# A change to a kernel

A Trainium2 kernel in Tile. Each change is traced through the code before it is run; then its result is given, and at the end why.

## The inputs

The reference program's inputs, by name, type and shape:

~~~text
L0_attn_x: float32 [1, 2048, 512]
L0_attn_w_qkv: float32 [1536, 512]
L0_attn_b_qkv: float32 [1536]
L0_attn_w_out: float32 [512, 512]
L0_attn_b_out: float32 [512]
L0_ffn_gate_W_packed: int32 [4096, 256]
L0_ffn_gate_scales: float32 [4096, 16]
L0_ffn_up_W_packed: int32 [4096, 256]
L0_ffn_up_scales: float32 [4096, 16]
L0_ffn_down_W_packed: int32 [512, 2048]
L0_ffn_down_scales: float32 [512, 128]
~~~

## The kernel

This version passes the check below.

~~~python
import math
from contextlib import ExitStack
import concourse.bass as bass
import concourse.tile as tile
from concourse import mybir
from concourse.masks import make_identity
from concourse._compat import with_exitstack
F32 = mybir.dt.float32
F16 = mybir.dt.float16
BF16 = mybir.dt.bfloat16
U32 = mybir.dt.uint32
I32 = mybir.dt.int32
AF = mybir.ActivationFunctionType
ALU = mybir.AluOpType
AX = mybir.AxisListType
P = 128
S = 2048
D = 512
H = 16
HD = 32
NT = S // P
NB = S // 512
NG = 8
NPAIR = H // 2
NQ = H // 4
EPS = 1e-5
STARTS = (0, 4, 12, 24)
MASKED = -1e30
@with_exitstack
def macaron_kernel(ctx: ExitStack, tc: tile.TileContext, x, packed, scales, wqk, bqk, wv, bv, wo, bo, out):
    nc = tc.nc
    PSUM = bass.MemoryType.PSUM
    const = ctx.enter_context(tc.tile_pool(name="const", bufs=1))
    res = ctx.enter_context(tc.tile_pool(name="res", bufs=1))
    small = ctx.enter_context(tc.tile_pool(name="small", bufs=2))
    store = ctx.enter_context(tc.tile_pool(name="store", bufs=1, space=bass.MemoryType.DRAM))
    ps_one = ctx.enter_context(tc.tile_pool(name="ps_one", bufs=7, space=PSUM))
    ps_acc = ctx.enter_context(tc.tile_pool(name="ps_acc", bufs=1, space=PSUM))
    xpair = [res.tile([P, 2, D], F32, tag=f"x{t}", name=f"x{t}") for t in range(NT // 2)]
    xs = [xpair[t // 2][:, t % 2, :] for t in range(NT)]
    def load_x(tb):
        for t in range(4 * tb, 4 * tb + 4):
            nc.sync.dma_start(out=xs[t], in_=x[t * P : (t + 1) * P, :])
    load_x(0)
    ident = const.tile([P, P], F32, tag="ident", name="ident")
    make_identity(nc, ident)
    eps = const.tile([P, 1], F32, tag="eps", name="eps")
    nc.gpsimd.memset(eps, EPS)
    ones_b = const.tile([P, P], BF16, tag="ones_b", name="ones_b")
    nc.gpsimd.memset(ones_b, 1.0)
    identb = const.tile([P, P], BF16, tag="identb", name="identb")
    make_identity(nc, identb)
    mask_f = const.tile([P, P], F32, tag="mask_f", name="mask_f")
    nc.gpsimd.memset(mask_f, 0.0)
    nc.gpsimd.affine_select(
        out=mask_f, in_=mask_f, compare_op=ALU.is_ge, fill=MASKED, base=0, pattern=[[-1, P]], channel_multiplier=1
    )
    mask_b = const.tile([P, P], BF16, tag="mask_b", name="mask_b")
    nc.gpsimd.tensor_copy(mask_b, mask_f)
    def norm_steps(phase, tb, t_out, temp, on_act=False):
        nm = f"{phase}_{tb}"
        mv = small.tile([P, 4, 2], F32, tag="mv", name=f"mv_{nm}")
        rstd = small.tile([P, 4], F32, tag="rstd", name=f"rstd_{nm}")
        nbias = small.tile([P, 4], F32, tag="nbias", name=f"nbias_{nm}")
        def moments(i):
            st = small.tile([P, 6], F32, tag="st", name=f"st_{nm}_{i}")
            nc.vector.bn_stats(out=st, in_=xs[4 * tb + i])
            nc.vector.bn_aggr(out=mv[:, i, :], in_=st)
        def stats(i):
            moments(i)
            moments(i + 1)
            if i == 2:
                nc.scalar.activation(rstd, mv[:, :, 1], AF.Sqrt, bias=eps)
                nc.vector.reciprocal(rstd, rstd)
                if on_act:
                    nc.vector.scalar_tensor_tensor(nbias, mv[:, :, 0], -1.0, rstd, ALU.mult, ALU.mult)
        xn = [None] * 4
        def normalize(i):
            xn[i] = temp(f"xn_{nm}_{i}")
            if on_act:
                nc.scalar.activation(xn[i], xs[4 * tb + i], AF.Identity, bias=nbias[:, i : i + 1], scale=rstd[:, i : i + 1])
            else:
                nc.vector.tensor_scalar(
                    xn[i], xs[4 * tb + i], mv[:, i, 0:1], rstd[:, i : i + 1], ALU.subtract, ALU.mult
                )
        def transpose(i):
            xnv = xn[i].rearrange("t (jc p b) -> t jc b p", jc=2, b=2)
            pt = ps_one.tile([P, 4, P], F32, tag="one", name=f"pt_{nm}_{i}")
            for k in range(4):
                nc.tensor.transpose(pt[:, k, :], xnv[:, k // 2, k % 2, :], ident)
            nc.scalar.copy(t_out[:, :, i * P : (i + 1) * P], pt)
        steps = [lambda i=i: stats(i) for i in (0, 2)]
        for i in range(5):
            if i < 4:
                steps.append(lambda i=i: normalize(i))
            if i > 0:
                steps.append(lambda i=i: transpose(i - 1))
        return steps
    def x_transposed(phase, tb):
        return res.tile([P, 4, 512], F32, tag=f"xT{tb}", name=f"xT_{phase}_{tb}")
    kept = {}
    def ffn(phase, finish, behind, ready=()):
        with tc.tile_pool(name=f"w{phase}", bufs=1) as wp, tc.tile_pool(name=f"dq{phase}", bufs=1) as dq, tc.tile_pool(
            name=f"act{phase}", bufs=1
        ) as ap:
            def load_codes(m, g, h):
                nm = f"{phase}_{m}_{g}_{h}"
                pk = dq.tile([P, 512], I32, tag="pk", name=f"pk_{nm}", bufs=2)
                sc = dq.tile([P, 512], F32, tag="sc", name=f"sc_{nm}", bufs=2)
                if m < 2:
                    cols = slice(256 * h, 256 * h + 256)
                    nc.sync.dma_start(out=pk.rearrange("p (c n) -> p c n", c=2), in_=packed[m][g][:, :, cols])
                    for c in range(2):
                        nc.sync.dma_start(
                            out=sc[:, bass.ts(c, 256)],
                            in_=scales[m][g, c][:, cols].unsqueeze(1).to_broadcast([8, 16, 256]),
                        )
                else:
                    nc.sync.dma_start(out=pk, in_=packed[m][g][:, h, :])
                    nc.sync.dma_start(out=sc, in_=scales[m][g, h].unsqueeze(1).to_broadcast([8, 16, 512]))
                return pk, sc
            def dequant_steps(m, g, h, pk, sc, dest):
                nm = f"{phase}_{m}_{g}_{h}"
                w = pk.bitcast(U32)
                mag = dq.tile([P, 512], U32, tag="mag", name=f"mag_{nm}")
                val = dq.tile([P, 512, 2], F16, tag="val", name=f"val_{nm}")
                f16 = mag.bitcast(F16)
                v16 = val.rearrange("p n b -> p (n b)")
                v32 = v16.bitcast(U32)
                tsc, stt = nc.vector.tensor_scalar, nc.vector.scalar_tensor_tensor
                def scaled(b):
                    o, v, s = dest(b), val[:, :, b], sc
                    if m < 2:
                        v, s = [t.rearrange("p (i n) -> p i n", i=4) for t in (v, s)]
                    else:
                        v, s = [t.rearrange("p (h n) -> p h n", h=2) for t in (v, s)]
                    stt(o, v, 0.25, s, ALU.mult, ALU.mult)
                return [
                    lambda: tsc(mag, w, 9, 0x0E00, ALU.logical_shift_left, ALU.bitwise_and),
                    lambda: stt(mag, w, 21, mag, ALU.logical_shift_left, ALU.bitwise_or),
                    lambda: tsc(mag, mag, 0x0E000E00, 0x40004000, ALU.bitwise_and, ALU.bitwise_or),
                    lambda: tsc(v32, w, 12, 0x8000, ALU.logical_shift_left, ALU.bitwise_and),
                    lambda: stt(w, w, 24, v32, ALU.logical_shift_left, ALU.bitwise_or),
                    lambda: tsc(v16, f16, 2.0, -4.0, ALU.mult, ALU.add),
                    lambda: nc.vector.tensor_tensor(v16, f16, v16, ALU.min),
                    lambda: stt(v32, w, 0x80008000, v32, ALU.bitwise_and, ALU.bitwise_or),
                    lambda: scaled(0),
                    lambda: scaled(1),
                ]
            def keep(key, w):
                kept[key] = store.tile(list(w.shape), F32, tag=f"kept_{key}", name=f"kept_{key}")
                nc.sync.dma_start(out=kept[key], in_=w)
            class Rows:
                def __init__(self, g, h):
                    self.w = wp.tile([P, 2, 7, 2, P], F32, tag="w", name=f"w_{phase}_{g}_{h}", bufs=2)
                    self.g, self.h = g, h
                    self.codes = [None, None]
                    if phase == 2:
                        nc.sync.dma_start(out=self.w, in_=kept[g, h])
                def load(self, m):
                    self.codes[m] = load_codes(m, self.g, self.h)
                def steps(self, m):
                    w = self.w[:, m]
                    a11, a21, a12, a22, s3, s2, s4 = [w[:, i] for i in range(7)]
                    eng = nc.gpsimd
                    return dequant_steps(
                        m, self.g, self.h, *self.codes[m],
                        lambda b: w[:, :4, b, :],
                    ) + [
                        lambda: eng.tensor_tensor(s3, a11, a21, ALU.subtract),
                        lambda: eng.tensor_tensor(a21, a21, a22, ALU.add),
                        lambda: eng.tensor_tensor(s2, a21, a11, ALU.subtract),
                        lambda: eng.tensor_tensor(s4, a12, s2, ALU.subtract),
                    ]
                def keep(self):
                    keep((self.g, self.h), self.w)
                def factors(self, m):
                    a11, s1, a12, a22, s3, s2, s4 = [self.w[:, m, i] for i in range(7)]
                    return [None, a11, a12, s4, a22, s1, s2, s3]
            xT, xsum = {}, {}
            def token_sums(tp, eng):
                b1, b2 = xT[2 * tp], xT[2 * tp + 1]
                t = xsum[tp] = wp.tile([P, 3, 2, 512], F32, tag=f"xsum{tp}", name=f"xsum_{phase}_{tp}")
                b11, b21, b12, b22 = b1[:, 0:2, :], b1[:, 2:4, :], b2[:, 0:2, :], b2[:, 2:4, :]
                t3, t2, t4 = [t[:, i] for i in range(3)]
                return [
                    lambda: eng.tensor_tensor(t3, b22, b12, ALU.subtract),
                    lambda: eng.tensor_tensor(b12, b12, b11, ALU.subtract),
                    lambda: eng.tensor_tensor(t2, b22, b12, ALU.subtract),
                    lambda: eng.tensor_tensor(t4, b21, t2, ALU.subtract),
                ]
            def token_factors(tp):
                b1, b2, t = xT[2 * tp], xT[2 * tp + 1], xsum[tp]
                b11, b21, t1, b22 = b1[:, 0:2, :], b1[:, 2:4, :], b2[:, 0:2, :], b2[:, 2:4, :]
                t3, t2, t4 = [t[:, i] for i in range(3)]
                return [None, b11, b21, b22, t4, t1, t2, t3]
            background = []
            def pump(n):
                for _ in range(min(n, len(background))):
                    background.pop(0)()
            def product(ps, a, b):
                for j in range(2):
                    nc.tensor.matmul(ps, lhsT=a[:, j, :], rhs=b[:, j, :], start=(j == 0), stop=(j == 1))
            stt, tt = nc.vector.scalar_tensor_tensor, nc.vector.tensor_tensor
            ORDER = (1, 2, 6, 7, 5, 4, 3)
            def slot(g, rows, tp, sums, fill, rate):
                b = token_factors(tp)
                inter = [
                    ap.tile(
                        [P, 2, 512], F32, tag=f"i{rows.h}_{tb}" if rows.h == 0 else f"i1_{tb % 2}",
                        name=f"inter_{phase}_{g}_{rows.h}_{tb}",
                    )
                    for tb in (2 * tp, 2 * tp + 1)
                ]
                gate = {}
                def gelu(cell, c):
                    nc.scalar.activation(c, c, AF.Gelu_apprx_tanh)
                    gate[cell] = c
                def gated(cell, c):
                    tt(inter[cell % 10 - 1][:, cell // 10 - 1, :], gate[cell], c, ALU.mult)
                for m, done in ((0, gelu), (1, gated)):
                    a = rows.factors(m)
                    nm = f"{phase}_{g}_{rows.h}_{tp}"
                    names = ("pg", "pu")
                    def temp(k, bufs=2):
                        return ap.tile([P, 512], F32, tag=k, name=f"{k}_{m}_{nm}", bufs=bufs)
                    for i in ORDER:
                        ps = ps_one.tile([P, 512], F32, tag="one", name=f"{names[m]}{i}_{nm}")
                        product(ps, a[i], b[i])
                        if i == 1:
                            u2 = temp("u2", 1)
                            nc.scalar.copy(u2, ps)
                        elif i == 2:
                            c11 = temp("c11")
                            tt(c11, ps, u2, ALU.add)
                            done(11, c11)
                        elif i == 6:
                            tt(u2, ps, u2, ALU.add)
                        elif i == 7:
                            u3 = temp("u3")
                            tt(u3, ps, u2, ALU.add)
                        elif i == 5:
                            u4 = temp("u4")
                            nc.scalar.copy(u4, ps)
                            c22 = temp("c22")
                            tt(c22, ps, u3, ALU.add)
                            nc.gpsimd.tensor_tensor(u4, u4, u2, ALU.add)
                            done(22, c22)
                        elif i == 4:
                            tt(u3, ps, u3, ALU.add)
                            done(21, u3)
                        else:
                            tt(u4, ps, u4, ALU.add)
                            done(12, u4)
                        pump(rate)
                        if sums:
                            sums.pop(0)()
                        if fill:
                            fill.pop(0)()
                return inter
            def down_pieces(g, tp, wd, inter):
                (i0a, i0b), (i1a, i1b) = inter
                s = ap.tile([P, 3, 2, 512], F32, tag="s", name=f"s_{phase}_{g}_{tp}")
                s3, s2, s4 = [s[:, i] for i in range(3)]
                eng, parts = (nc.gpsimd, 2) if phase == 1 else (nc.vector, 1)
                sums = []
                for q in range(parts):
                    cols = bass.ts(q, 512 // parts)
                    a11, a21, a12, a22, d3, d2, d4 = [t[:, :, cols] for t in (i0a, i0b, i1a, i1b, s3, s2, s4)]
                    sums += [
                        lambda o=d3, x=a11, y=a21: eng.tensor_tensor(o, x, y, ALU.subtract),
                        lambda o=a21, x=a21, y=a22: eng.tensor_tensor(o, x, y, ALU.add),
                        lambda o=d2, x=a21, y=a11: eng.tensor_tensor(o, x, y, ALU.subtract),
                        lambda o=d4, x=a12, y=d2: eng.tensor_tensor(o, x, y, ALU.subtract),
                    ]
                a = [None, i0a, i1a, s4, i1b, i0b, s2, s3]
                b11, t1, b21, b22, t3, t2, t4 = [wd[:, i] for i in range(7)]
                b = [None, b11, b21, b22, t4, t1, t2, t3]
                u = {}
                def piece(i, q):
                    nm = f"{phase}_{g}_{tp}_{q}"
                    ps = ps_one.tile([P, 2, 256], F32, tag="one", name=f"po{i}_{nm}")
                    for j in range(2):
                        for k in range(2):
                            nc.tensor.matmul(
                                ps[:, j, :], lhsT=a[i][:, k, bass.ts(2 * q + j, P)], rhs=b[i][:, k, :],
                                start=(k == 0), stop=(k == 1),
                            )
                    x1, x2 = xpair[4 * tp + q], xpair[4 * tp + 2 + q]
                    x11, x12, x21, x22 = [x_[:, :, h : h + 256] for x_ in (x1, x2) for h in (0, 256)]
                    def from_bank(dst, other):
                        stt(dst, ps, 0.5, other, ALU.mult, ALU.add)
                    def add(dst, other):
                        nc.gpsimd.tensor_tensor(dst, dst, other, ALU.add)
                    def copied(key, bufs):
                        u[key, q] = ap.tile([P, 2, 256], F32, tag=f"d{key}", name=f"d{key}_{nm}", bufs=bufs)
                        nc.scalar.mul(u[key, q], ps, 0.5)
                    if i == 1:
                        copied(2, 2)
                    elif i == 2:
                        from_bank(x11, x11)
                        add(x11, u[2, q])
                    elif i == 4:
                        from_bank(x21, x21)
                    elif i == 6:
                        from_bank(u[2, q], u[2, q])
                    elif i == 5:
                        copied(4, 1)
                        from_bank(x22, x22)
                        add(u[4, q], u[2, q])
                    elif i == 7:
                        from_bank(u[2, q], u[2, q])
                        add(x21, u[2, q])
                        add(x22, u[2, q])
                    else:
                        from_bank(u[4, q], u[4, q])
                        add(x12, u[4, q])
                        if g == NG - 1:
                            for t0 in (8 * tp + 2 * q, 8 * tp + 4 + 2 * q):
                                for t in (t0, t0 + 1):
                                    finish(t)
                order = [(i, q) for q in range(2) for i in (1, 2, 4)] + [(i, q) for q in range(2) for i in (6, 5, 7, 3)]
                return sums, [lambda i=i, q=q: piece(i, q) for i, q in order]
            def down_steps(wd, g):
                steps = []
                for c in range(2):
                    steps += dequant_steps(2, g, c, *load_codes(2, g, c), lambda b, c=c: wd[:, 2 * c : 2 * c + 2, b, :])
                b11, b12, b21, b22, t3, t2, t4 = [wd[:, i] for i in range(7)]
                eng = nc.gpsimd
                return steps + [
                    lambda: eng.tensor_tensor(t3, b22, b12, ALU.subtract),
                    lambda: eng.tensor_tensor(b12, b12, b11, ALU.subtract),
                    lambda: eng.tensor_tensor(t2, b22, b12, ALU.subtract),
                    lambda: eng.tensor_tensor(t4, b21, t2, ALU.subtract),
                ]
            def run(steps):
                for f in steps:
                    f()
            def normed(nm):
                return ap.tile([P, D], F32, tag="u3", name=nm, bufs=2)
            rows = Rows(0, 0)
            if phase == 1:
                rows.load(0)
                load_x(1)
                rows.load(1)
                load_x(2)
                load_x(3)
            for tb in range(NB):
                xT[tb] = ready[tb] if tb < len(ready) else x_transposed(f"f{phase}", tb)
            norms = [norm_steps(f"f{phase}", tb, xT[tb], normed) if tb >= len(ready) else [] for tb in range(NB)]
            run(norms[0])
            if phase == 1:
                run(rows.steps(0))
            run(norms[1] + token_sums(0, nc.vector))
            if phase == 1:
                run(rows.steps(1))
            background += norms[2] + norms[3] + token_sums(1, nc.gpsimd)
            fill = ([], [])
            for g in range(NG):
                second = Rows(g, 1)
                if phase == 1:
                    for m in range(2):
                        second.load(m)
                    for m in range(2):
                        background += second.steps(m)
                    rows.keep()
                first = [slot(g, rows, 0, *fill, 2 if g > 0 else 4)]
                pump(1 << 30)
                wd = wp.tile([P, 7, 2, 256], F32, tag="wd", name=f"wd_{phase}_{g}")
                if phase == 1:
                    background += down_steps(wd, g)
                    second.keep()
                else:
                    nc.sync.dma_start(out=wd, in_=kept[g])
                first.append(slot(g, rows, 1, [], [], 1))
                last = [slot(g, second, 0, [], [], 1)]
                pump(1 << 30)
                fill = down_pieces(g, 0, wd, [first[0], last[0]])
                if g + 1 < NG:
                    rows = Rows(g + 1, 0)
                    if phase == 1:
                        for m in range(2):
                            rows.load(m)
                            background += rows.steps(m)
                if phase == 1:
                    keep(g, wd)
                last.append(slot(g, second, 1, *fill, 2))
                pump(1 << 30)
                fill = down_pieces(g, 1, wd, [first[1], last[1]])
            run(fill[0])
            steps = behind(normed)
            for i, piece in enumerate(fill[1]):
                piece()
                if i > 1:
                    run(steps[:2])
                    del steps[:2]
            run(steps)
    def attention(xT, xT_f):
        with tc.tile_pool(name="aw", bufs=1) as aw, tc.tile_pool(name="qk", bufs=1) as qkp, tc.tile_pool(
            name="pp", bufs=3
        ) as pp, tc.tile_pool(name="an", bufs=2) as an:
            wqk_sb = aw.tile([P, 2, 4, P], F32, tag="wqk", name="wqk_0")
            nc.sync.dma_start(out=wqk_sb, in_=wqk[0])
            wv_sb = aw.tile([P, 4, D], F32, tag="wv", name="wv_sb")
            bv_sb = aw.tile([P, D], F32, tag="bv", name="bv_sb")
            bqk_sb = aw.tile([P, 2, NQ], F32, tag="bqk", name="bqk_sb")
            bo_sb = aw.tile([P, D], F32, tag="bo", name="bo_sb")
            wo_sb = aw.tile([P, 4, D], F32, tag="wo", name="wo_sb")
            nc.sync.dma_start(out=bqk_sb, in_=bqk)
            nc.sync.dma_start(out=wv_sb, in_=wv)
            nc.sync.dma_start(out=bv_sb, in_=bv.partition_broadcast(P))
            nc.sync.dma_start(out=wo_sb, in_=wo)
            nc.sync.dma_start(out=bo_sb, in_=bo.partition_broadcast(P))
            qT = [qkp.tile([P, S], F32, tag=f"qT{i}", name=f"qT{i}") for i in range(2)]
            kT = [qkp.tile([P, S], F32, tag=f"kT{i}", name=f"kT{i}") for i in range(2)]
            mrow = qkp.tile([P, S], BF16, tag="mrow", name="mrow")
            split = [qkp.tile([P, 4, 64], BF16, tag=f"split{i}", name=f"split{i}") for i in range(2)]
            for t in split:
                nc.gpsimd.memset(t, 0.0)
            dens = [qkp.tile([P, 512], F32, tag=f"den{i}", name=f"den{i}") for i in range(2)]
            for t in dens:
                nc.gpsimd.memset(t, 1.0)
            vaug = qkp.tile([P, NT, NPAIR // 2, 3 * HD], F32, tag="vaug", name="vaug")
            for t in range(NT):
                nc.gpsimd.memset(vaug[:, t, :, HD : 2 * HD], 1.0)
            def normed(nm):
                return an.tile([P, D], F32, tag="both", name=nm)
            norms = []
            for tb in (2, 3):
                xT.append(x_transposed("a", tb))
                norms += norm_steps("a", tb, xT[tb], normed, True)
            def project_qk(u):
                w = wqk_sb
                if u > 0:
                    w = aw.tile([P, 2, 4, P], F32, tag="wqk", name=f"wqk_{u}")
                    nc.sync.dma_start(out=w, in_=wqk[u])
                def piece(tb, j):
                    ps = ps_one.tile([P, 512], F32, tag="one", name=f"pqk_{u}_{j}_{tb}")
                    for k in range(4):
                        nc.tensor.matmul(ps, lhsT=w[:, j, k, :], rhs=xT[tb][:, k, :], start=(k == 0), stop=(k == 3))
                    bias = bqk_sb[:, j, u : u + 1]
                    if j == 0 or u == 0:
                        nc.scalar.activation((qT, kT)[j][u % 2][:, bass.ts(tb, 512)], ps, AF.Identity, bias=bias)
                    else:
                        nc.vector.tensor_scalar(kT[u % 2][:, bass.ts(tb, 512)], ps, bias, None, ALU.add)
                return [lambda tb=tb, j=j: piece(tb, j) for tb in range(NB) for j in range(2)]
            def project_v(half):
                def piece(t2):
                    ps = ps_one.tile([P, 2, 256], F32, tag="one", name=f"pv_{half}_{t2}")
                    for i in range(2):
                        t = 2 * t2 + i
                        for k in range(4):
                            nc.tensor.matmul(
                                ps[:, i, :],
                                lhsT=xT[t // 4][:, k, (t % 4) * P : (t % 4 + 1) * P],
                                rhs=wv_sb[:, k, bass.ts(half, 256)],
                                start=(k == 0),
                                stop=(k == 3),
                            )
                    for i in range(2):
                        nc.vector.tensor_tensor(
                            vaug[:, 2 * t2 + i, :, :].rearrange("p h (b d) -> p h b d", d=HD)[:, :, ::2, :],
                            ps[:, i, :].rearrange("p (h b d) -> p h b d", b=2, d=HD),
                            bv_sb[:, bass.ts(half, 256)].rearrange("p (h b d) -> p h b d", b=2, d=HD),
                            ALU.add,
                        )
                return [lambda t2=t2: piece(t2) for t2 in range(NT // 2)]
            def project_out(u):
                def piece(t):
                    po = ps_one.tile([P, 512], F32, tag="one", name=f"pp_{u}_{t}")
                    nc.tensor.matmul(
                        po, lhsT=attnT[u][:, bass.ts(t, P)], rhs=wo_sb[:, u, :], start=True, stop=True
                    )
                    nc.vector.tensor_tensor(xs[t], po, xs[t], ALU.add)
                return [lambda t=t: piece(t) for t in range(NT)]
            def quadrant(p, a):
                r = 2 * (p % 2) + a
                return slice(HD * r, HD * r + HD)
            later, divisions = [], []
            pending, avs = [], [None]
            def run_later(now):
                while later and later[0][0] <= now:
                    later.pop(0)[1]()
            def maxima(p):
                q, k = qT[(p // 2) % 2], kT[(p // 2) % 2]
                for g in range(NB):
                    parts = an.tile([P, 2, 4, g + 1], F32, tag=f"parts{g}", name=f"parts_{p}_{g}")
                    steps = [(i, kb) for i in range(4) for kb in range(g)] + [(i, g) for i in (3, 2, 1, 0)]
                    for i, kb in steps:
                        n = 512 if kb < g else (i + 1) * P
                        ps = [None, None]
                        on_pe = p == 0 and kb == g
                        def matmuls(a):
                            r = quadrant(p, a)
                            ps[a] = ps_one.tile([P, 512], F32, tag="one", name=f"pm_{p}_{g}_{i}_{kb}_{a}")
                            nc.tensor.matmul(
                                ps[a][:, :n], lhsT=q[r, bass.ts(4 * g + i, P)], rhs=k[r, kb * 512 : kb * 512 + n],
                                start=True, stop=not on_pe,
                            )
                        def mask():
                            if on_pe:
                                for a in range(2):
                                    nc.tensor.matmul(ps[a][:, n - P : n], lhsT=identb, rhs=mask_b, start=False, stop=True)
                        def rest(now):
                            for a in range(2):
                                if kb == g and not on_pe:
                                    own = ps[a][:, n - P : n]
                                    nc.vector.tensor_tensor(own, own, mask_f, ALU.add)
                                nc.vector.tensor_reduce(parts[:, a, i, kb : kb + 1], ps[a][:, :n], AX.X, ALU.max)
                            if i == 0 and kb == g:
                                finish(now)
                        def finish(now):
                            nmax = an.tile([P, 2, 4], F32, tag="nmax", name=f"nmax_{p}_{g}")
                            nc.vector.tensor_reduce(nmax, parts, AX.X, ALU.max, negate=True)
                            sp = split[g % 2]
                            left = nmax
                            for j in range(3):
                                piece = sp.rearrange("p i (a c) -> p a i c", c=HD)[:, :, :, j]
                                nc.gpsimd.tensor_copy(piece, left)
                                if j < 2:
                                    nxt = an.tile([P, 2, 4], F32, tag=f"left{j}", name=f"left{j}_{p}_{g}")
                                    nc.gpsimd.tensor_tensor(nxt, left, piece, ALU.subtract)
                                    left = nxt
                            def rows(g=g, sp=sp):
                                h = slice(64 * (p % 2), 64 * (p % 2) + 64)
                                row = ps_one.tile([P, 512], BF16, tag="one", name=f"row_{p}_{g}")
                                for b in range(4):
                                    nc.tensor.transpose(row[h, bass.ts(b, P)], sp[:, b, :], identb)
                                nc.scalar.copy(mrow[h, bass.ts(g, 512)], row[h, :])
                            later.append((now + 3, rows))
                        yield matmuls, mask, rest, kb == g
            attnT = {}
            def attend(p):
                q, k, m = qT[(p // 2) % 2], kT[(p // 2) % 2], mrow
                if p % 2 == 0:
                    attnT[p // 2] = an.tile([P, S], F32, tag="attnT", name=f"attnT_{p // 2}", bufs=3)
                dst = attnT[p // 2]
                def values(g, c, off, pt):
                    if c == 0:
                        avs[0] = ps_acc.tile([P, 512], F32, tag="acc", name=f"av_{p}_{g}")
                    av = avs[0]
                    for a in range(2):
                        nc.tensor.matmul(
                            av[64 * a : 64 * a + 64, off:],
                            lhsT=vaug[:, c, p % 4, HD * a : HD * a + 2 * HD],
                            rhs=pt[:, a, off:],
                            start=(c == 0),
                            stop=(c == 4 * g + 3),
                        )
                    if c == 4 * g + 3:
                        both = an.tile([P, 512], F32, tag="both", name=f"both_{p}_{g}")
                        nc.scalar.copy(both, av)
                        rc = dens[g % 2]
                        for a in range(2):
                            v0, d0 = (0, HD) if a == 0 else (3 * HD, 2 * HD)
                            nc.sync.dma_start(out=rc[v0 : v0 + HD, :], in_=both[d0 : d0 + HD, :])
                        def chunk(j):
                            nc.vector.reciprocal(rc[:, bass.ts(j, P)], rc[:, bass.ts(j, P)])
                            for a in range(2):
                                v = slice(3 * HD * a, 3 * HD * a + HD)
                                nc.gpsimd.tensor_tensor(
                                    dst[quadrant(p, a), bass.ts(4 * g + j, P)],
                                    both[v, bass.ts(j, P)], rc[v, bass.ts(j, P)], ALU.mult,
                                )
                        divisions.extend([lambda: None] * 2 + [lambda j=j: chunk(j) for j in range(4)])
                for g in range(NB):
                    for c in range(4 * g + 4):
                        off = max(0, c - 4 * g) * P
                        ps = [None, None]
                        def maxrows(a):
                            r = quadrant(p, a)
                            ps[a] = ps_one.tile([P, 512], F32, tag="one", name=f"ps_{p}_{g}_{c}_{a}")
                            nc.tensor.matmul(
                                ps[a][:, off:],
                                lhsT=ones_b[r.start : r.start + 3, :],
                                rhs=m[r.start : r.start + 3, g * 512 + off : (g + 1) * 512],
                                start=True, stop=False,
                            )
                        def matmuls(a):
                            r = quadrant(p, a)
                            nc.tensor.matmul(
                                ps[a][:, off:],
                                lhsT=k[r, bass.ts(c, P)],
                                rhs=q[r, g * 512 + off : (g + 1) * 512],
                                start=False, stop=True,
                            )
                        def rest():
                            pt = pp.tile([P, 2, 512], F32, tag="pt", name=f"pt_{p}_{g}_{c}")
                            scale = 1.0 / math.sqrt(HD)
                            plain = off
                            if c >= 4 * g:
                                plain = off + P
                                own = pt[:, :, off:plain]
                                for a in range(2):
                                    nc.scalar.copy(own[:, a], ps[a][:, off:plain])
                                nc.gpsimd.affine_select(
                                    out=own, in_=own, compare_op=ALU.is_ge, fill=MASKED, base=0,
                                    pattern=[[0, 2], [1, P]], channel_multiplier=-1,
                                )
                            if plain < 512:
                                for a in range(2):
                                    nc.scalar.activation(pt[:, a, plain:], ps[a][:, plain:], AF.Exp, scale=scale)
                            if plain > off:
                                nc.scalar.activation(own, own, AF.Exp, scale=scale)
                            pending.append(lambda args=(g, c, off, pt): values(*args))
                            if len(pending) > 2:
                                pending.pop(0)()
                        yield maxrows, matmuls, rest, c >= 4 * g
            now = 0
            def spread(*lists):
                out = [[] for _ in range(NB)]
                for pieces in lists:
                    n = len(pieces) // NB
                    for g in range(NB):
                        out[g] += pieces[n * g : n * g + n]
                return out
            def block_of(n):
                return max(g for g in range(NB) if STARTS[g] <= n)
            def after_step(diagonal, fill):
                nonlocal now
                now += 1
                run_later(now)
                if divisions:
                    divisions.pop(0)()
                if diagonal:
                    for _ in range(-(-len(fill[0]) // fill[1])):
                        fill[0].pop(0)()
                    fill[1] -= 1
            qk, v = project_qk(0), project_v(0)
            for piece in qk[:4]:
                piece()
                for step in norms[:3]:
                    step()
                del norms[:3]
            fill = qk[4:6] + v[:2] + qk[6:8] + v[2:]
            for n, (matmuls, mask, rest, diagonal) in enumerate(maxima(0)):
                for a in range(2):
                    matmuls(a)
                mask()
                rest(now)
                now += 1
                run_later(now)
                for step in norms[:2]:
                    step()
                del norms[:2]
                if n >= 4 and (n - STARTS[block_of(n)]) % (block_of(n) + 1) == 0:
                    fill.pop(0)()
            assert not fill
            plan = {
                0: lambda: spread(project_qk(1)),
                2: lambda: spread(project_qk(2)),
                3: lambda: spread(project_out(0)),
                4: lambda: spread(project_v(1)[2:] + [lambda: None] * 2, project_qk(3)),
                5: lambda: spread(project_out(1)),
            }
            for p in range(NPAIR):
                fills = plan[p]() if p in plan else [[] for _ in range(NB)]
                if p == 4:
                    for piece in project_v(1)[:2]:
                        piece()
                extra = {}
                if p + 1 == NPAIR:
                    o2, o3 = project_out(2), project_out(3)
                    fills = [o2[:4], o2[4:8], o2[8:12] + o3[:4], o2[12:] + o3[8:12]]
                    for i in range(4):
                        extra.setdefault(STARTS[3] + 1 + 2 * i, []).append(o3[4 + i])
                    for tb in range(2):
                        xT_f.append(x_transposed("f2", tb))
                        steps = norm_steps(
                            "f2", tb, xT_f[tb], lambda nm: an.tile([P, D], F32, tag="xn", name=nm)
                        )
                        for i, step in enumerate(steps):
                            extra.setdefault(STARTS[3] + (2 + i if tb == 0 else 9 + i // 2), []).append(step)
                ahead = maxima(p + 1) if p + 1 < NPAIR else iter(())
                for n, (maxrows, matmuls, rest, diagonal) in enumerate(attend(p)):
                    if n in STARTS:
                        fill = [fills[STARTS.index(n)], 4]
                    if p == 0 and n < NT:
                        nc.gpsimd.tensor_tensor(xs[n], xs[n], bo_sb, ALU.add)
                    other = next(ahead, None)
                    for a in range(2):
                        maxrows(a)
                        if other:
                            other[0](a)
                    for a in range(2):
                        matmuls(a)
                    if other:
                        other[1]()
                        other[2](now)
                    rest()
                    after_step(diagonal, fill)
                    for step in extra.get(n, ()):
                        step()
            assert not later
            while pending:
                pending.pop(0)()
            while divisions:
                divisions.pop(0)()
            for piece in o3[12:]:
                piece()
    xT_a = []
    def norms_behind(temp):
        steps = []
        for tb in range(2):
            xT_a.append(x_transposed("a", tb))
            steps += norm_steps("a", tb, xT_a[tb], temp)
        return steps
    ffn(1, lambda t: None, norms_behind)
    xT_f = []
    attention(xT_a, xT_f)
    ffn(2, lambda t: nc.sync.dma_start(out=out[t * P : (t + 1) * P, :], in_=xs[t]), lambda temp: [], xT_f)
def kernel(
    L0_attn_x,
    L0_attn_w_qkv,
    L0_attn_b_qkv,
    L0_attn_w_out,
    L0_attn_b_out,
    L0_ffn_gate_W_packed,
    L0_ffn_gate_scales,
    L0_ffn_up_W_packed,
    L0_ffn_up_scales,
    L0_ffn_down_W_packed,
    L0_ffn_down_scales,
):
    import numpy as np
    import concourse.bacc as bacc
    from concourse.bass_utils import run_bass_kernel_spmd
    def rows(w):
        return np.asarray(w).reshape(NG, 2, P, 2, -1)
    def codes(w):
        return rows(w).reshape(NG, 2, P, 2, 2, P).transpose(0, 5, 4, 1, 3, 2).reshape(NG, P, 2, 512)
    def blocks(s):
        return rows(s).reshape(NG, 2, P, 2, 2, 8).transpose(0, 4, 5, 1, 3, 2).reshape(NG, 2, 8, 512)
    wqkv, bqkv = np.asarray(L0_attn_w_qkv), np.asarray(L0_attn_b_qkv)
    layout = {
        "x": np.asarray(L0_attn_x).reshape(S, D),
        "gate_codes": codes(L0_ffn_gate_W_packed),
        "gate_scales": blocks(L0_ffn_gate_scales),
        "up_codes": codes(L0_ffn_up_W_packed),
        "up_scales": blocks(L0_ffn_up_scales),
        "down_codes": np.asarray(L0_ffn_down_W_packed).T.reshape(NG, 2, P, D).transpose(0, 2, 1, 3),
        "down_scales": np.asarray(L0_ffn_down_scales).T.reshape(NG, 2, 8, D),
        "wqk": wqkv[: 2 * D].reshape(2, NQ, P, 2, P, 2).transpose(1, 4, 0, 3, 5, 2).reshape(NQ, P, 2, 4, P),
        "bqk": bqkv[: 2 * D].reshape(2, NQ, P).transpose(2, 0, 1),
        "wv": wqkv[2 * D :].reshape(D, 2, P, 2).transpose(2, 1, 3, 0).reshape(P, 4, D),
        "bv": bqkv[2 * D :],
        "wo": np.asarray(L0_attn_w_out).T.reshape(4, P, D).transpose(1, 0, 2),
        "bo": np.asarray(L0_attn_b_out),
    }
    nc = bacc.Bacc("TRN2", target_bir_lowering=False, num_devices=1)
    arrays, t = {}, {}
    for name, a in layout.items():
        a = np.ascontiguousarray(a)
        arrays[f"in_{name}"] = a
        t[name] = nc.dram_tensor(f"in_{name}", a.shape, mybir.dt.from_np(a.dtype), kind="ExternalInput").ap()
    out = nc.dram_tensor("out_0", (S, D), F32, kind="ExternalOutput").ap()
    names = ("gate", "up", "down")
    with tile.TileContext(nc) as tc:
        with tc.manual_schedule():
            macaron_kernel(
                tc, t["x"], [t[f"{n}_codes"] for n in names], [t[f"{n}_scales"] for n in names],
                t["wqk"], t["bqk"], t["wv"], t["bv"], t["wo"], t["bo"], out,
            )
    r = run_bass_kernel_spmd(nc, [arrays], core_ids=[0])
    return r.results[0]["out_0"].reshape(1, S, D)
~~~

## The check

Each version is built for the chip and then run in the instruction-level simulator with its race detector on. The run must end, and the outputs must be finite and agree with the reference within bounds. A version can fail by a data race, a semaphore race, a deadlock, NaN or inf, wrong values, a read of memory that it has not written, or a refusal by the build. The simulator fills memory that was never written with NaN and refuses most reads of bytes that still belong to an earlier tile. Tile gives a tile its slot at its first write; tiles of one tag take their slots in the order in which the code first writes them, while other ready work may be reordered; a deadlock over slots is found when the kernel is built.

## Change 1, to the kernel above

~~~diff
--- before.py
+++ after.py
@@ -616,11 +616,11 @@
                 return out
             def block_of(n):
                 return max(g for g in range(NB) if STARTS[g] <= n)
-            def after_step(diagonal, fill):
+            def after_step(diagonal, fill, masks):
                 nonlocal now
                 now += 1
                 run_later(now)
-                if divisions:
+                if divisions and not (diagonal and masks):
                     divisions.pop(0)()
                 if diagonal:
                     for _ in range(-(-len(fill[0]) // fill[1])):
@@ -688,7 +688,7 @@
                         other[1]()
                         other[2](now)
                     rest()
-                    after_step(diagonal, fill)
+                    after_step(diagonal, fill, other is not None)
                     for step in extra.get(n, ()):
                         step()
             assert not later
~~~

### Trace

1. Hunks in order.
 - `after_step(diagonal, fill, masks)` gains an argument, and `if divisions and not (diagonal and masks)` makes the pop of `divisions` conditional. The queued `chunk(j)` closures touch `dens[g % 2]` (two fixed SBUF tiles), `both` (pool `an`, tag "both", bufs=2) and `attnT`.
 - The call passes `other is not None`, which is whether `maxima(p + 1)` still yields.
 No shape, bank, tag or semaphore is edited; only the moment at which chunks are issued moves.

2. When is `masks` true? `maxima` yields, per g, 4g steps with kb<g plus 4 with kb=g: 4+8+12+16 = 40. `attend(p)` also yields 40. So `other` is set at every n for p=0..6, and None throughout p=7, where `iter(())` is used. Diagonal steps (`c >= 4 * g`) are n=0-3, 8-11, 20-23 and 36-39. For p<7, pops therefore happen only at n=4-7, 12-19 and 24-35, which is 24 per p.

3. When are entries pushed? `values` extends `divisions` by `[lambda: None] * 2` plus four chunks when c == 4g+3. `pending` delays it: step n appends and then pops the entry of n-2. Blocks end at n=3, 11, 23 and 39, so pushes fall at n=5, 13, 25 and at n=1 of the next p. Each push happens inside `rest()`, ahead of `after_step`. That gives 24 entries per p against 24 pops: the balance is exact, so the question is lag.

4. p=0 by hand, writing Bg for block g.
 - n=5 pushes B0; pops at 5, 6, 7 take no-op, no-op, c0. Nothing is popped at 8-11. n=12 takes c1.
 - n=13 pushes B1 and pops B0 c2; n=14 takes B0 c3; 15 and 16 take B1's no-ops; 17, 18, 19 take B1 c0, c1, c2. n=24 takes B1 c3.
 - n=25 pushes B2. Its `both` takes the slot of B0, whose last chunk went out at 14, and it reuses `dens[0]`, also finished. Pops 25-30 finish B2.
 The first p keeps two blocks' distance, so no fault appears there.

5. p=1 by hand.
 - n=1: `rest()` runs values for p=0, g=3: `both_0_3` takes B1's slot (finished at n=24 of p=0) and `dens[1]` receives its DMAs. Steps 1-3 are diagonal with `masks` true, so no pop.
 - n=4: pop no-op.
 - n=5: push p=1 g=0 (`both_1_0` in B2's slot, `dens[0]`; B2 finished). Pop the second no-op of `both_0_3`.
 - n=6: c0. n=7: c1. n=8-11: none.
 - n=12: c2.
 - n=13: `rest()` first runs values for p=1, g=1, and only afterwards does `after_step` pop c3 of `both_0_3`.

6. Does the late c3 matter? At n=13 the code issues `both = an.tile(... tag="both")` and `nc.scalar.copy(both, av)` for `both_1_1`. With bufs=2 and live tiles `both_0_3` and `both_1_0`, the first write of `both_1_1` needs the slot of `both_0_3`. That slot is free only after every accessor of `both_0_3`, including c3's `nc.gpsimd.tensor_tensor(... both[v, bass.ts(j, P)], rc[v, ...])`, which the code writes later.

7. Could c3 simply run earlier and free the slot? c3 begins with `nc.vector.reciprocal(rc[:, bass.ts(j, P)], ...)` on `dens[1]`. Before it in code stand the n=13 DMAs `nc.sync.dma_start(out=rc[v0 : v0 + HD, :], in_=both[d0 : d0 + HD, :])` into the same `dens[1]`, all 512 columns. The reciprocal depends on those DMAs; they read `both_1_1`; that needs the scalar copy; that needs the slot of `both_0_3`; that needs c3's multiply, which needs the reciprocal. The cycle closes, and `tc.manual_schedule()` leaves no escape through reordering. Had the slot not blocked, c3 would divide by the wrong denominators, but the wait comes first.

8. Was the old distance safe? With a pop at every step, `both_0_3` finished at n=6 of p=1, seven steps before n=13. The condition alone creates the overlap.

9. Remaining places, briefly. `project_out(0)` at p=3 reads `attnT[0]`, written by p=0 and 1; the lag is under half a p, so those chunks are written earlier in code. At p=7 `masks` is false, so pops resume at each step: g=3 of p=6 is pushed at n=1 and finished by n=6, g=0 is finished by n=12, before `o3[:4]` at n=20. `after_step` has one caller, which passes three arguments.

10. Weighing: the cycle at p=1, n=13 is certain, since it comes from code order, which `tc.manual_schedule()` fixes on every engine, and a two-slot tag. Stale denominators in `dens[1]` would be met only if the slot wait did not exist. The forecast is a deadlock over the "both" slots, found while the kernel is built.

Verdict before the run: it deadlocks (chance of passing: 4 in 100).

### Result

The version deadlocked.

~~~text
DeadlockException: Deadlock detected!
Tile both_1_1_7728 (needed by I-7729, InstTensorCopy from kernel.py::552) is waiting for a slot of tag 'both' of pool 'an' (bufs=2); all of that tag's slots are held by both_0_3_7429, both_1_0_7532.
Tile av_1_2_7756 (needed by I-7757, InstMatmult from kernel.py::543) is waiting for a slot of tag 'acc' of pool 'ps_acc' (bufs=1); all of that tag's slots are held by av_1_1_7557.
If the tiles on a line above must be live at the same time, raise bufs= for their tag or give some of them another tag.
  line 758, in kernel: with tile.TileContext(nc) as tc:
~~~

## Trying a fix

Steps 5 to 7 hold: `both_1_1_7728` needs the slot of `both_0_3_7429`, whose c3 stands after it; `av_1_2_7756` waits behind `av_1_1_7557`. A repair must finish the older block by n=7, by popping faster between diagonals, which keeps the diagonal hold whole.

~~~diff
--- before.py
+++ after.py
@@ -621,6 +621,7 @@
                 now += 1
                 run_later(now)
-                if divisions and not (diagonal and masks):
-                    divisions.pop(0)()
+                if not (diagonal and masks):
+                    for _ in range(min(len(divisions), 1 + (len(divisions) > 6))):
+                        divisions.pop(0)()
                 if diagonal:
                     for _ in range(-(-len(fill[0]) // fill[1])):
~~~

At p=1 the pops at n=4 to 7 are 1, 2, 2, 2, so all six entries of `both_0_3` are out before n=13. `both_1_0` ends at n=14, `both_1_1` at n=24 and `both_1_2` at n=30, each before its slot and its `dens` tile are reused. The queue is then empty, so later p repeat this. The `attnT` columns come no later than their readers. A hidden second fault is the only risk left. Chance of passing: 94 in 100.

The patched version passed the check.

The run confirms the build order and the values in simulation; the patched version was not run on a chip. The patch cures the slot cycle and keeps every diagonal hold, but gives up one entry per step: at p=1, n=5, 6, 7, 13 and 14 pop two. "must finish the older block by n=7" is too strict: n=12 suffices. "later p repeat this" fails at p=7, where `masks` is false.

## Why change 1 failed

While both slots of a two-slot tag are held, the first write of a third tile waits until one holder's last access has finished, so that access must stand earlier in code or be able to move ahead of the write. Here `both_0_3`'s stands later and cannot move ahead, because its reciprocal follows the DMAs that refill `dens[1]` from the new tile; `both_1_0`'s also stands later and cannot move ahead, because `tc.manual_schedule()` keeps its chunks behind that reciprocal. The cycle comes from code order, which `tc.manual_schedule()` fixes on every engine, and `bufs=2`. Before the change, a pop at every step finished the older block at n=6, ahead of both the slot's reuse and the refill at n=13.

On a chip. The build stops while the instructions are being ordered, so no program exists and nothing reaches a chip.

The trace in hindsight. The forecast was right. Steps 5 to 7 decided it: the p=1 count and the cycle through `dens[1]`.

Step 9 is false in "before `o3[:4]` at n=20": block 2's fill holds `o2[8:12]` first and two pieces go per diagonal step, so `o3[:4]` is issued at n=22 and 23. The trace did not foresee the wait for the `acc` slot, a consequence of the same stall. Step 7's wrong denominators, had the slot not blocked, were not run; the patched version lacks that overlap, as the older block's chunks end at n=7.

To carry over. When a change withholds pops from a queue of deferred work, balanced totals are not enough: count, past the first trip, whether each tile's last reader stands in code before the first write of the tile that reuses its slot, or can still move ahead of it. A reader of a fixed buffer such as `dens` must stand in code before the buffer is rewritten.
